# Gated cross-attention block followed by a gated feed-forward with quantized operands

A Trainium2 kernel in raw Bass, and a series of changes to it. Each change is traced through the code, then its result is given.

The kernel works through the rows in groups of 512. For each group it normalizes x, projects queries, keys and values from fp16 high and low parts, forms exponentials of the scores, multiplies by the values and adds the gated output to the residual. Each engine runs its own `body`, which finishes attention for group j while it prepares group i, and a feed-forward phase follows. PE writes projections to `pj`, scores to `spair` and value products to `obank` or `pj[2]`, while ACT and DVE read these PSUM banks and SP moves data by DMA. Counting semaphores such as `s_mm`, `exp_done`, `pv_mm`, `norm_done` and `x1_ready` order the engines and say when a bank or buffer may be reused.

## The inputs

The reference program's inputs, by name, type and shape:

~~~text
x: float32 [32, 256, 512]
ctx_1024: float32 [32, 256, 512]
g_xattn: float32 [1]
g_ffn: float32 [1]
L0_xattn_Wq: float32 [512, 512]
L0_xattn_bq: float32 [512]
L0_xattn_Wk: float32 [512, 512]
L0_xattn_bk: float32 [512]
L0_xattn_Wv: float32 [512, 512]
L0_xattn_bv: float32 [512]
L0_xattn_Wo: float32 [512, 512]
L0_xattn_bo: float32 [512]
L0_ffn_clip_x: float32 [1]
L0_ffn_clip_down: float32 [1]
L0_ffn_w_gate: float32 [1408, 512]
L0_ffn_w_up: float32 [1408, 512]
L0_ffn_w_down: float32 [512, 1408]
~~~

## The kernel

This version passes the check below. Parts that the changes do not touch are left out, as marked.

~~~python
from contextlib import ExitStack
import concourse.bass as bass
from concourse import mybir
F32 = mybir.dt.float32
F16 = mybir.dt.float16
I32 = mybir.dt.int32
BF16 = mybir.dt.bfloat16
ALU = mybir.AluOpType
ACT = mybir.ActivationFunctionType
AX_X = mybir.AxisListType.X
RMAX = bass.bass_isa.ReduceOp.max
P = 128
WS = 16.0
QMAX = 127.0
MAGIC = 1.5 * 2.0 ** 23
EPS = 1e-5
NEWTON = 3
RSQRT_BITS = 1597463007.0
HIST = ("hi", "lo")
def gated_block_kernel(nc, x, ctx, g_xattn, g_ffn, Wq, bq, Wk, bk, Wv, bv, Wo, bo,
                       clip_x, clip_down, w_gate, w_up, w_down, out):
    B, S, D = x.shape
    I = w_gate.shape[0]
    H = 16
    DK = D // H
    G = 2 * S
    NG = B * S // G
    NT = G // P
    KC = D // P
    HPC = P // DK
    IC = I // P
    KH = S // P
    NU = H * 2 // 2
    NGR = NU // 2
    assert G == 512 and KC == 4 and NT == 4 and I % P == 0 and KH == 2
    SC = WS * WS
    STK = 6 * 16
# ... lines 38 to 40 left out
    h_dram = nc.dram_tensor("h_spill", [NG, P, IC * G], F32, kind="Internal").ap()
    qk_dram = nc.dram_tensor("qk_spill", [KC, P, 4, G], F16, kind="Internal").ap()
    wgu_dram = nc.dram_tensor("wgu_turned", [P, 2 * (w_gate.shape[0] // P), x.shape[2]], BF16, kind="Internal").ap()
    wd_dram = nc.dram_tensor("wd_turned", [P, w_gate.shape[0] // P, x.shape[2]], BF16, kind="Internal").ap()
    es = ExitStack()
    with es:
        sem_names = {}
        def sem(name):
            return es.enter_context(nc.semaphore(name))
        def alloc(stack, name, shape, dt):
            return stack.enter_context(nc.sbuf_tensor(name, shape, dt))
# ... lines 52 to 61 left out
        def col(k):
            return small[:, k:k + 1]
# ... lines 64 to 125 left out
        pbs = [es.enter_context(nc.psum_tensor(f"bank{n}", [P, 512], F32)) for n in range(4, 8)]
        spair = [es.enter_context(nc.psum_tensor(f"spair{n}", [P, 2, 512], F32)) for n in range(2)]
# ... lines 128 to 135 left out
        const_done = sem("const_done")
        stack_ready = sem("stack_ready")
        w_in = [sem(f"w_in{n}") for n in range(4)]
        ones_ready = sem("ones_ready")
        w_hi = sem("w_hi")
        w_lo = sem("w_lo")
        w_turned = sem("w_turned")
        w_copied_v = sem("w_copied_v")
        w_copied_s = sem("w_copied_s")
        x_in = sem("x_in")
        c_in = sem("c_in")
        x_stats = sem("x_stats")
        x_mv = sem("x_mv")
        x_rstd = sem("x_rstd")
        var_eps = [sem("x_var_eps"), sem("x1_var_eps")]
        guessed = [sem("x_rstd_guessed"), sem("x1_rstd_guessed")]
        newton = [sem("x_newton"), sem("x1_newton")]
        x_norm = sem("x_norm")
        x_hi = sem("x_hi")
# ... lines 155 to 183 left out
        x1_ready = sem("x1_ready")
        x1_stored = sem("x1_stored")
        x1_stats = sem("x1_stats")
        x1_mv = sem("x1_mv")
        x1_rstd = sem("x1_rstd")
        x1_dev = sem("x1_dev")
        x1_max = sem("x1_max")
        x1_ends = sem("x1_ends")
        x1_far = sem("x1_far")
        x1_top_half = sem("x1_top_half")
        warm = sem("warm")
        m1_spread = sem("m1_spread")
        x0_mm = sem("x0_mm")
        bv_hi = sem("bv_hi")
        bv_lo = sem("bv_lo")
        bo_mm = sem("bo_mm")
        bo_ready = sem("bo_ready")
        fw_in = sem("fw_in")
        fw_max = sem("fw_max")
# ... lines 203 to 247 left out
        def wait(eng, sem, value, alone=False):
            if isinstance(value, int):
                if value > 0:
                    eng.wait_ge(sem, value)
                return
            eng.wait_ge(sem, value)
            if alone:
                eng.sem_inc(waits_passed, 1)
# ... lines 256 to 265 left out
        NPAIR = IC
        NPIECE = NPAIR + KC
        def piece_cols(k):
            return (2 * k, 2 * k + 2) if k < NPAIR else (2 * IC + k - NPAIR, 2 * IC + k - NPAIR + 1)
        def piece_loads(k):
            return 32 * min(k + 1, NPAIR) + 16 * max(k + 1 - NPAIR, 0)
        def piece_turns(k):
            return 32 * min(k + 1, NPAIR) + 48 * max(k + 1 - NPAIR, 0)
        def piece_rounds(k):
            return 2 * min(k + 1, NPAIR) + max(k + 1 - NPAIR, 0)
        def piece_tile(buf, a):
            return buf[:, a * D:a * D + D]
# ... lines 278 to 281 left out
        KEPT = 6
        NS = NG - KEPT
        ORDER = [NG - 6, NG - 5, NG - 2, NG - 1, NG - 4, NG - 3]
        hq = [w[:, :, :].rearrange("p t d -> p (t d)") for w in (wgT, wuT)]
        KEPT_H = [hk[:, :], yh[:, :], hb[:, 0, :], hb[:, 1, :], hres[:, 0, :], hres[:, 1, :]]
        def h_place(n, par):
            return KEPT_H[ORDER.index(n)] if isinstance(n, int) and n >= NS else hb[:, par, :]
        RING = [KEPT_H[0]] + KEPT_H[2:]
        def h_read(m):
            return KEPT_H[m] if m < KEPT else RING[(m - KEPT) % len(RING)]
        PIECES = [(0, 2), (2, 6), (6, IC)]
        def w_bank(u):
            return spair[(u // 2) % 2][:, u % 2, :] if u < 2 * KC else obank[:, :]
        def x0_bank(t):
            return (obank, *pj)[t]
        def x0_place(t):
            return xT[:, :, :, t * P:t * P + P].rearrange("p k s q -> p s k q")
        def x0_turned(t):
            return x0_bank(t)[:, :].bitcast(F16).rearrange("p (s k q) -> p s k q", s=2, k=KC)
        def by_vector(u):
            return u < 2 * KC and u % 2 == 0
        def copied(u):
            if u < 2 * KC:
                return u // 2 + 1
            return u - KC + 1
        def chunk_side(i, g):
            return (g % KC, g // KC) if i == 0 else (g // 2, g % 2)
        def halves_of(i, c):
            return KC + c + 1 if i == 0 else i * 8 + 2 * c + 2
        LAST = NG - 1
        def chunk_batch(j, g):
            return (g % KC, g // KC) if j == LAST else (g // 2, g % 2)
        def x1_bank(j, t):
            return pj[t % 2] if j == LAST else pj[t % 3]
        def pv_bank(j, g):
            return pj[2] if j == LAST and g % 2 == 1 else obank
        @block.sync
        def _(sp):
            sp.dma_start(xbuf[:, :, :], xg[0]).then_inc(x_in, 16)
            sp.dma_start(small[:, GX:GX + 1], g_xattn.partition_broadcast(P)).then_inc(small_in, 16)
            sp.dma_start(small[:, GF:GF + 1], g_ffn.partition_broadcast(P)).then_inc(small_in, 16)
            sp.dma_start(small[:, CX:CX + 1], clip_x.partition_broadcast(P)).then_inc(small_in, 16)
            sp.dma_start(small[:, CD:CD + 1], clip_down.partition_broadcast(P)).then_inc(small_in, 16)
            sp.dma_start(w_buf[0], w_nat[0]).then_inc(w_in[0], 16)
            sp.dma_start(w_buf[1], w_nat[1]).then_inc(w_in[1], 16)
            sp.dma_start(cbuf[:, :, :], cg[0]).then_inc(c_in, 16)
            for m in range(2, 4):
                sp.dma_start(w_buf[m], w_nat[m]).then_inc(w_in[m], 16)
            def load_x(n):
                wait(sp, x_hi, n * NT, alone=True)
                wait(sp, x_lo, n * NT, alone=True)
                sp.dma_start(xbuf[:, :, :], xg[n]).then_inc(x_in, 16)
            def load_c(n):
                wait(sp, c_hi, n * NT, alone=True)
                wait(sp, c_lo, n * NT, alone=True)
                sp.dma_start(cbuf[:, :, :], cg[n]).then_inc(c_in, 16)
            def turn_x(n):
                wait(sp, qk_mm, n * 8 if n != 1 else KC)
# ... lines 340 to 355 left out
            def stack(i, j, c):
                wait(sp, spilled[c], i * 16 + 16, alone=True)
                if j is not None:
                    wait(sp, s_mm, j * NU + 4 * c + 4, alone=True)
                heads = qk_dram[c].rearrange("(a r) k t -> r k a t", a=HPC)
                for quad, pick in ((0, (0, 2)), (1, (0, 3)), (2, (1, 2))):
# ... lines 362 to 364 left out
            def mrow(i):
                wait(sp, mT_ready, i + 1, alone=True)
                sp.dma_start(stacks[96:97, 0, :, :].rearrange("o h (r q) -> o (h r) q", q=P),
                             mT[:, :]).then_inc(mrow_in, 16)
            def load_res(j):
                wait(sp, x1_stored, j * 16, alone=True)
                wait(sp, x1_dev, j * NT, alone=True)
                sp.dma_start(xres[:, :, :], xg[j]).then_inc(res_in, 16)
            def store_x1(j):
                wait(sp, x1_ready, j * NT + NT, alone=True)
                sp.dma_start(og[j], xres[:, :, :]).then_inc(x1_stored, 16)
            load_x(1)
# ... lines 377 to 415 left out
            def body(i, j, par, more, first=False):
                mrow(j)
                if first:
                    stack(0, None, 2)
                    stack(0, None, 3)
                    load_c(2)
                    load_x(2)
                    wait(sp, w_hi, 1)
                    wait(sp, w_lo, 1)
                    load_res(0)
                else:
                    store_x1(j - 1)
                    store_piece(j - 1)
                load_piece(j)
                spill(i, 0)
                spill(i, 1)
                if not first:
                    load_res(j)
                stack(i, j, 0)
                stack(i, j, 1)
                if more > 0:
                    turn_c(i + 1, 1 - par)
                if more > 1:
                    load_c(i + 2)
                spill(i, 2)
                spill(i, 3)
                if more > 0:
                    turn_x(i + 1)
                stack(i, j, 2)
                stack(i, j, 3)
                if more > 1:
                    load_x(i + 2)
                turn_piece(j)
# ... lines 449 to 467 left out
            def load_f(n, par):
                wait(sp, f_top, 2 * (n - 1), alone=True)
                sp.dma_start(x2[:, par, :, :], og[n]).then_inc(f_in[par], 16)
            def store_h(n, par):
                wait(sp, h_done, (n + 1) * IC, alone=True)
                sp.dma_start(h_dram[n], hb[:, par, :]).then_inc(h_out[par], 16)
# ... lines 474 to 491 left out
            def load_res3(m):
                sp.dma_start(r3[m % 3], og[group_of[m]]).then_inc(r_in[m % 3], 16)
            def load_h(k):
                wait(sp, ht_done, k + 2 if k > 0 else 1)
                sp.dma_start(RING[k % len(RING)], h_dram[k]).then_inc(h_in[k % len(RING)], 16)
            def store_y(m):
                wait(sp, y_ready, (m + 1) * NT)
                sp.dma_start(og[group_of[m]], y3[m % 3]).then_inc(y_out[m % 3], 16)
            def store_y_tiles(m):
                for t in range(NT):
                    wait(sp, y_ready, m * NT + t + 1)
                    sp.dma_start(og[group_of[m]][:, t, :], y3[m % 3][:, t, :]).then_inc(y_out[m % 3], 16)
# ... lines 504 to 532 left out
            def low_c(n, t):
                wait(pool, c_hi, n * NT + t + 1)
                wait(pool, cT_in, n * 128)
                pool.tensor_tensor(cl[:, t, :], cbuf[:, t, :], ch[:, t, :], ALU.subtract).then_inc(c_lo, 1)
# ... lines 537 to 558 left out
            def x_rstds(n):
                root(n, 0)
# ... lines 561 to 567 left out
            def residual(j, t):
                wait(pool, res_in, j * 16 + 16)
                pool.tensor_tensor(xres[:, t, :], xres[:, t, :], tgbo[:, :], ALU.add).then_inc(res_bias, 1)
            def x1_rstds(j):
                root(j, 1)
# ... lines 573 to 588 left out
            def body(j, nxt):
                for g in range(NGR):
                    if nxt is not None:
                        if g < NT:
                            low_c(nxt, g)
                        else:
                            low_x(nxt, g - NT)
                    if g > 0:
                        o_low(j, g - 1)
                    if g == 2 and nxt is not None:
                        x_rstds(nxt)
                    if g >= NT:
                        residual(j, g - NT)
                o_low(j, NGR - 1)
                x1_rstds(j)
# ... lines 604 to 619 left out
        def _(act):
            def constants():
                act.wait_ge(small_in, 64)
                act.activation(small[:, TGX:TGX + 1], small[:, GX:GX + 1], ACT.Tanh).then_inc(tanh_done, 1)
                act.activation(small[:, TGF:TGF + 1], small[:, GF:GF + 1], ACT.Tanh).then_inc(tanh_done, 1)
                act.activation(small[:, EX:EX + 1], small[:, CX:CX + 1], ACT.Exp, scale=-1.0).then_inc(sig_exp, 1)
                act.activation(small[:, ED:ED + 1], small[:, CD:CD + 1], ACT.Exp, scale=-1.0).then_inc(sig_exp, 1)
            def high_c(n, t):
                if t == 0:
# ... lines 629 to 631 left out
            def high_x(n, t):
                wait(act, x_norm, n * NT + t + 1)
                if t == 0:
                    wait(act, xT_in, n * 128)
                act.activation(xh[:, t, :], xbuf[:, t, :], ACT.Copy).then_inc(x_hi, 1)
            def qk_high(i, g):
                c, w = chunk_side(i, g)
                wait(act, qk_mm, i * 8 + g + 1)
                wait(act, spilled[c], i * 16)
                act.activation(parts[:, c, 2 * w, :], pj[(g + 1) % 3][:, :], ACT.Identity,
                               bias=bqk[:, w, c:c + 1]).then_inc(qk_hi, 1)
            def v_copy(i, t):
                wait(act, v_mm, i * NT + t + 1)
                act.activation(v[:, t, :], pj[(2 + t) % 3][:, :], ACT.Copy, scale=1.0 / WS).then_inc(v_ready, 1)
            def exps(j, u):
                wait(act, s_mm, j * NU + u + 1)
                wait(act, pv_mm, j * NGR + u // 2 - 1 + 2)
                act.activation(pr[:, u % 4, :, :, :].rearrange("p a b q -> p (a b q)"),
                               spair[u % 2][:, :, :].rearrange("p a q -> p (a q)"), ACT.Exp,
                               scale=1.0 / (SC * float(DK) ** 0.5)).then_inc(exp_done, 1)
            def o_high(j, g):
                c, b = chunk_batch(j, g)
                wait(act, norm_done, j * NGR + g + 1)
                wait(act, v_mm, j * NT + NT)
                act.activation(oh[:, c, b * S:b * S + S], o32[:, g % 4, :], ACT.Copy).then_inc(o_hi, 1)
            def mT_copy(i):
                wait(act, mT_mm, i + 1)
                wait(act, mrow_in, i * 16)
                act.activation(mT[:, :], obank[0:H * 2 * KH, 0:P], ACT.Copy, scale=-1.0 / SC).then_inc(mT_ready, 1)
            act.dma_start(bqk[:, 0, :], bq.rearrange("(c p) -> p c", p=P), allow_slow_non_contiguous=True).then_inc(bias_in, 16)
            act.dma_start(bqk[:, 1, :], bk.rearrange("(c p) -> p c", p=P), allow_slow_non_contiguous=True).then_inc(bias_in, 16)
            act.dma_start(bqk[:, 2, :], bv.rearrange("(c p) -> p c", p=P), allow_slow_non_contiguous=True).then_inc(bias_in, 16)
            act.dma_start(tgbo[:, :], bo.partition_broadcast(P)).then_inc(bias_in, 16)
            def w_high(m):
                act.wait_ge(w_in[m], 16)
                wait(act, w_turned, 4 * m - 4)
                act.activation(w_hb[m % 2], w_buf[m], ACT.Copy, scale=WS).then_inc(w_hi, 1)
            def w_copy(u):
                wait(act, w_turned, u + 1)
                act.activation(wT[u // KC][:, u % KC, :, :].rearrange("p a e -> p (a e)"), w_bank(u).bitcast(F16),
                               ACT.Copy).then_inc(w_copied_s, 1)
            def x0_copy(t):
                wait(act, x0_mm, t + 1)
                act.activation(x0_place(t), x0_turned(t), ACT.Copy).then_inc(xT_in, 32)
# ... lines 676 to 715 left out
            def body(i, j, nxt):
                mT_copy(j)
                if i is not None:
                    qk_high(i, 0)
                exps(j, 0)
                exps(j, 1)
                if i is not None:
                    qk_high(i, 1)
                for g in range(NGR - 1):
                    exps(j, 2 * g + 2)
                    exps(j, 2 * g + 3)
                    if i is not None and g + 2 < 8:
                        qk_high(i, g + 2)
                    if g > 0:
                        o_high(j, g - 1)
                    if nxt is not None:
                        if g < NT:
                            high_c(nxt, g)
                        else:
                            high_x(nxt, g - NT)
                    if i is not None and g in (4, 5):
                        piece_round(j, g - 4)
                o_high(j, NGR - 2)
                if i is not None:
                    v_copy(i, 0)
                if nxt is not None:
                    high_x(nxt, NT - 1)
                o_high(j, NGR - 1)
                if i is not None:
                    for t in range(1, NT):
                        v_copy(i, t)
# ... lines 747 to 765 left out
            def x_round(n, r, par, t):
                x_spread(n, r, par, t)
                x_scale(n, par, t)
# ... lines 769 to 803 left out
        def _(dve):
# ... lines 805 to 807 left out
            def constants():
                dve.wait_ge(tanh_done, 2)
                dve.wait_ge(bias_in, 64)
                dve.tensor_scalar(small[:, TGX256:TGX256 + 1], small[:, TGX:TGX + 1], 1.0 / SC, None,
                                  ALU.mult).then_inc(const_done, 1)
                dve.tensor_scalar(tgbo[:, :], tgbo[:, :], small[:, TGX:TGX + 1], None, ALU.mult).then_inc(const_done, 1)
                dve.tensor_scalar(bqk[:, 0:2, :], bqk[:, 0:2, :], WS, None, ALU.mult).then_inc(const_done, 1)
                dve.tensor_scalar(small[:, TGX16:TGX16 + 1], small[:, TGX:TGX + 1], 1.0 / WS, None, ALU.mult).then_inc(const_done, 1)
                dve.wait_ge(sig_exp, 2)
# ... lines 817 to 826 left out
            def w_copy(u):
                wait(dve, w_turned, u + 1)
                dve.tensor_copy(wT[u // KC][:, u % KC, :, :].rearrange("p a e -> p (a e)"),
                                w_bank(u).bitcast(F16)).then_inc(w_copied_v, 1)
            def guess(n, which):
                src, moments = ((mv, x_mv), (mv2, x1_mv))[which]
                wait(dve, moments, n * NT + NT)
                dve.tensor_scalar(ve[:, which, :], src[:, :, 1], EPS, None, ALU.add).then_inc(var_eps[which], 1)
                wait(dve, var_eps[which], n + 1)
                dve.tensor_scalar(rt[:, which, :].bitcast(I32), ve[:, which, :].bitcast(I32), -0.5, RSQRT_BITS,
                                  ALU.mult, ALU.add).then_inc(guessed[which], 1)
            def x_tile_stats(n, t):
                wait(dve, x_in, n * 16 + 16)
                dve.bn_stats(bst[:, t, :], xbuf[:, t, :]).then_inc(x_stats, 1)
            def x_moments(n):
                for t in range(NT):
                    wait(dve, x_stats, n * NT + t + 1, alone=True)
                    dve.bn_aggr(mv[:, t, :], bst[:, t, :]).then_inc(x_mv, 1)
                guess(n, 0)
            def x_prep_stats(n):
                for t in range(NT):
                    x_tile_stats(n, t)
                x_moments(n)
# ... lines 850 to 855 left out
            def x_prep_norm(n):
                for t in range(NT):
                    x_norm_tile(n, t)
# ... lines 859 to 863 left out
            def norm(j, g):
                wait(dve, pv_mm, j * NGR + g + 1 + 2)
                if g >= 4:
                    wait(dve, o_hi, j * NGR + g - 3)
                    wait(dve, o_lo, j * NGR + g - 3)
                bank = pv_bank(j, g)
                dve.transpose(sT[:, :], bank[:, S:2 * S]).then_inc(sums_turned, 1)
                wait(dve, sums_turned, j * NGR + g + 1)
                dve.reciprocal(rT[:, :], sT[:, 0:S:32]).then_inc(recip_done, 1)
                wait(dve, recip_done, j * NGR + g + 1)
                dve.transpose(rs[:, g % 2, :].rearrange("p (b e) -> p b e", e=32),
                              rT[:, :].unsqueeze(2).to_broadcast([P, S // 32, 32])).then_inc(recip_spread, 1)
                wait(dve, recip_spread, j * NGR + g + 1)
                dve.tensor_tensor(o32[:, g % 4, :], bank[:, 0:S], rs[:, g % 2, :], ALU.mult).then_inc(norm_done, 1)
            def key_max(i, u):
                c, b, half = u // 4, (u // 2) % 2, u % 2
                h = HPC * c + 2 * half
                wait(dve, max_mm, i * NU + u + 1)
                dve.tensor_reduce(mx[:, h:h + 2, b, :], spair[u % 2][:, :, :].rearrange("p a (q k) -> p a q k", q=KH),
                                  AX_X, ALU.max).then_inc(max_done, 1)
            def value_bias():
                for c in range(KC):
                    dve.tensor_scalar(bvr[:, 0, c, :], ones32[:, :], bqk[:, 2, c:c + 1], None, ALU.mult).then_inc(bv_hi, 1)
                for c in range(KC):
                    wait(dve, bv_hi, c + 1)
# ... lines 889 to 894 left out
            def x1_tile(j, t):
                wait(dve, o_mm, j * NT + t + 1)
                wait(dve, res_bias, j * NT + t + 1)
                dve.scalar_tensor_tensor(out=xres[:, t, :], in0=x1_bank(j, t)[:, :],
                                         scalar=small[:, TGX256:TGX256 + 1], in1=xres[:, t, :],
                                         op0=ALU.mult, op1=ALU.add).then_inc(x1_ready, 1)
            def x1_tile_stats(j, t):
                wait(dve, x1_ready, j * NT + t + 1)
                dve.bn_stats(bst2[:, t, :], xres[:, t, :]).then_inc(x1_stats, 1)
            def x1_measure(j):
# ... lines 905 to 909 left out
                wait(dve, x1_rstd, j + 1)
                wait(dve, x1_mv, j * NT + NT)
                at = bass.ds(j * NT, NT)
                dve.scalar_tensor_tensor(out=shift2[:, at], in0=mv2[:, :, 0], scalar=-1.0, in1=r2[:, :],
                                         op0=ALU.mult, op1=ALU.mult)
                dve.tensor_copy(rstd2[:, at], r2[:, :])
            def x1_spread(j, t):
                dve.tensor_scalar(ndev[:, t, :], xres[:, t, :], mv2[:, t, 0:1], r2[:, t:t + 1],
                                  ALU.subtract, ALU.mult).then_inc(x1_dev, 1)
            def x1_top(j, half):
                at = bass.ds(j * NT + 2 * half, 2)
                wait(dve, x1_dev, j * NT + 2 * half + 2)
                op = dve.tensor_reduce(amax2[:, at], ndev[:, 2 * half:2 * half + 2, :], AX_X, ALU.max,
                                       apply_absolute_value=True)
                op.then_inc(x1_top_half if half == 0 else x1_max, 1)
            def x1_tile_ends(t):
                wait(dve, x1_ready, LAST * NT + t + 1)
                dve.tensor_reduce(xends[:, 0, t:t + 1], xres[:, t, :], AX_X, ALU.max).then_inc(x1_ends, 1)
                dve.tensor_reduce(xends[:, 1, t:t + 1], xres[:, t, :], AX_X, ALU.min).then_inc(x1_ends, 1)
            def x1_far_ends():
                wait(dve, x1_ends, 2 * NT)
                wait(dve, x1_mv, LAST * NT + NT)
                dve.tensor_tensor(xends[:, 0, :], xends[:, 0, :], mv2[:, :, 0], ALU.subtract).then_inc(x1_far, 1)
                dve.tensor_tensor(xends[:, 1, :], mv2[:, :, 0], xends[:, 1, :], ALU.subtract).then_inc(x1_far, 1)
                wait(dve, x1_far, 2)
                dve.tensor_tensor(xends[:, 0, :], xends[:, 0, :], xends[:, 1, :], ALU.max).then_inc(x1_far, 1)
            def x1_top_last():
                wait(dve, x1_far, 3)
                wait(dve, x1_rstd, LAST + 1)
                dve.tensor_tensor(amax2[:, LAST * NT:NG * NT], xends[:, 0, :], r2[:, :], ALU.mult).then_inc(x1_max, 1)
            def piece_max(k):
                a, b = piece_cols(k)
                wait(dve, fw_in, piece_loads(k))
                src = wf[:, 0:2 * D].rearrange("p (t d) -> p t d", d=D) if k < NPAIR else wf[:, :]
                dve.tensor_reduce(wsc[:, a:b], src, AX_X, ALU.max, apply_absolute_value=True).then_inc(fw_max, 1)
            def piece_scale(k):
                a, b = piece_cols(k)
# ... lines 947 to 950 left out
            def piece_int(k):
                n = 2 * D if k < NPAIR else I
                wait(dve, fw_round, piece_rounds(k))
                wait(dve, fw_turned, piece_turns(k - 1) if k > 0 else 0)
                dve.tensor_scalar(wi[:, 0:n], wf[:, 0:n], MAGIC, QMAX, ALU.subtract, ALU.min).then_inc(fw_top, 1)
                wait(dve, fw_top, k + 1)
                dve.tensor_scalar(wi[:, 0:n], wi[:, 0:n], -QMAX - 1.0, None, ALU.max).then_inc(fw_int, 1)
            x_prep_stats(0)
            def x0_copy(t):
                wait(dve, x0_mm, t + 1)
                dve.tensor_copy(x0_place(t), x0_turned(t)).then_inc(xT_in, 32)
# ... lines 962 to 993 left out
            def body(i, j, before, nxt):
# ... lines 995 to 999 left out
                for g in range(NGR - 1):
# ... lines 1001 to 1006 left out
                            x_tile_stats(nxt, 2 * g + 1)
                        if g == 1:
                            x_moments(nxt)
                        if g >= 3:
                            x_norm_tile(nxt, g - 3)
                    if before is not None:
                        if g < 2:
                            x1_spread(before, 2 * g)
                            x1_spread(before, 2 * g + 1)
                        if g in (1, 3):
                            x1_top(before, g // 2)
                    if i is not None:
                        if g == 3:
                            piece_max(j)
                            piece_scale(j)
                        if g == (6 if j < NPAIR else 5):
                            piece_int(j)
                    else:
                        if g == 3:
                            wait(dve, fw_scale, NPIECE)
# ... lines 1027 to 1058 left out
                    for t in range(2, NT):
                        x1_tile_ends(t)
                    x1_far_ends()
            body(1, 0, None, 2)
            for i in range(2, NG):
                body(i, i - 1, i - 2, i + 1 if i + 1 < NG else None)
            body(None, NG - 1, NG - 2, None)
            x1_top_last()
            dve.wait_ge(x1_max, NG)
            dve.wait_ge(x1_top_half, NG - 1)
            dve.tensor_reduce(small[:, M1:M1 + 1], amax2[:, :], AX_X, ALU.max).then_inc(m1_part, 1)
            dve.wait_ge(m1_part, 1)
            dve.wait_ge(diag_mm, 1)
            dve.tensor_scalar(diag[:, 0, :], id32[:, :], small[:, M1:M1 + 1], None, ALU.mult).then_inc(m1_part, 1)
            x1_shifts(NG - 1)
            dve.wait_ge(m1_spread, 1)
            dve.tensor_reduce(small[:, M1A:M1A + 1], pj[2][:, 0:P], AX_X, ALU.max).then_inc(m1_all, 1)
            dve.wait_ge(const_done, 8)
            dve.wait_ge(m1_all, 1)
# ... lines 1078 to 1084 left out
            def first_ints():
                for t in range(NT):
                    wait(dve, f_round, t + 1)
                    if t < NT - 1:
                        dve.tensor_scalar(xq[:, t, :], x2[:, 0, t, :], MAGIC, QMAX, ALU.subtract,
                                          ALU.min).then_inc(f_tile_top, 1)
                        wait(dve, f_tile_top, t + 1)
                        dve.tensor_scalar(xq[:, t, :], xq[:, t, :], -QMAX - 1.0, None, ALU.max).then_inc(f_tile_int, 1)
                    else:
                        dve.tensor_scalar(xq[:, t, :], x2[:, 0, t, :], MAGIC, QMAX, ALU.subtract,
                                          ALU.min).then_inc(f_top, 2)
                        wait(dve, f_top, 2)
                        dve.tensor_scalar(xq[:, t, :], xq[:, t, :], -QMAX - 1.0, None, ALU.max).then_inc(f_int, 1)
                wait(dve, f_turned, 2)
                dve.tensor_copy(xqT[:, 0, 2:4, :].rearrange("p a e -> p (a e)"), pj[1][:, :].bitcast(BF16)).then_inc(f_ready, 1)
            def f_limit(n, par, half, first=False):
                if half == 0:
                    if first:
                        wait(dve, f_turned, 2)
                    else:
                        wait(dve, f_dma, (n - 1) * 64)
                wait(dve, f_round, n * NT + 2 * half + 2)
                part = slice(2 * half, 2 * half + 2)
                dve.tensor_scalar(xq[:, part, :], x2[:, par, part, :], MAGIC, QMAX, ALU.subtract,
                                  ALU.min).then_inc(f_top, 1)
            def f_floor(n, half):
                wait(dve, f_top, n * 2 + half + 1)
                part = slice(2 * half, 2 * half + 2)
                dve.tensor_scalar(xq[:, part, :], xq[:, part, :], -QMAX - 1.0, None, ALU.max).then_inc(f_int, 1)
            def h_tile(n, par, t):
                k = par * IC + t
# ... lines 1116 to 1120 left out
            def h_measure(n, par, t):
                wait(dve, h_done, n * IC + t + 1)
                dve.tensor_reduce(amaxh[:, bass.ds(n * IC + t, 1)], h_place(n, par)[:, t * G:t * G + G], AX_X,
                                  ALU.max, apply_absolute_value=True).then_inc(h_max, 1)
            def group(n, par, r, nxt, first=False):
                wait(dve, h_out[par], r * 16)
# ... lines 1127 to 1182 left out
        def _(pe):
# ... lines 1184 to 1186 left out
            def w_piece(u):
# ... lines 1188 to 1196 left out
                for s, src in enumerate((w_hb[m % 2], w_lb[m % 2])):
                    for t in range(NT):
                        last = pe.transpose(dst[:, s * D + t * P:s * D + t * P + P],
                                            src[:, t, k * P:k * P + P], id16[:, :])
                last.then_inc(w_turned, 1)
            def x0_piece(t):
                wait(pe, x_hi, t + 1)
                wait(pe, x_lo, t + 1)
                for s, part in enumerate((xh, xl)):
                    for k in range(KC):
                        last = pe.transpose(x0_turned(t)[:, s, k, :], part[:, t, k * P:k * P + P], id16[:, :])
                last.then_inc(x0_mm, 1)
            for t in range(NT):
                x0_piece(t)
            for u in range(KC):
                w_piece(u)
            def three(dst, pairs, first=0, end=KC):
# ... lines 1214 to 1219 left out
                return last
            def qk(i, g, par, before=None, part=None):
                c, w = chunk_side(i, g)
                src = (xT, cT[:, par, :, :, :])[w]
                if c == 0 and w == 0:
                    wait(pe, xT_in, i * 128 + 128)
                if c == 0 and w == 1:
                    wait(pe, cT_in, i * 128 + 128)
                if i == 0 and c == 0:
                    wait(pe, w_copied_v, copied(KC * w + KC - 2))
                    wait(pe, w_copied_s, copied(KC * w + KC - 1))
                if g >= 3:
                    wait(pe, qk_lo, i * 8 + g - 2)
                elif before is not None:
                    wait(pe, x1_ready, before * NT + 2 + g)
                elif i > 0:
                    wait(pe, v_ready, i * NT)
                pairs = [([wT[w][:, k, s, c * P:c * P + P] for s in range(2)], [src[:, k, s, :] for s in range(2)])
                         for k in range(KC)]
                dst = pj[(g + 1) % 3][:, :]
                if part == 0:
                    three(dst, pairs, 0, KC // 2)
                elif part == 1:
                    three(dst, pairs, KC // 2, KC).then_inc(qk_mm, 1)
                else:
                    three(dst, pairs).then_inc(qk_mm, 1)
            def vproj(i, t, par):
                if t < 3:
                    wait(pe, qk_lo, i * 8 + (8, 6, 7)[t])
                else:
                    wait(pe, v_ready, i * NT + 1)
                three(pj[(2 + t) % 3][:, :],
                      [([cT[:, par, k, s, t * P:t * P + P] for s in range(2)], [wT[2][:, k, s, :] for s in range(2)])
                       for k in range(KC)]).then_inc(v_mm, 1)
            def oproj(j, t, i):
                if j == LAST and t < 2:
                    wait(pe, o_hi, j * NGR + KC)
                    wait(pe, o_lo, j * NGR + KC)
                else:
                    wait(pe, o_hi, j * NGR + NGR)
                    wait(pe, o_lo, j * NGR + NGR)
                if j == LAST:
                    wait(pe, x1_ready, j * NT + t - 1 if t >= 2 else j * NT)
                elif t < 3:
                    wait(pe, v_ready, i * NT + 2 + t)
                else:
                    wait(pe, x1_ready, j * NT + 1)
                three(x1_bank(j, t)[:, :],
                      [([w_[:, k, t * P:t * P + P] for w_ in (oh, ol)], [wT[3][:, k, s, :] for s in range(2)])
                       for k in range(KC)]).then_inc(o_mm, 1)
            def max_pair(i, m):
                c, b = m // 2, m % 2
                if b == 0:
                    wait(pe, qk_hi, halves_of(i, c))
                if m > 0:
                    wait(pe, max_done, i * NU + 2 * m)
                else:
                    wait(pe, exp_done, i * NU)
                for qh in range(KH):
                    for a in range(HPC):
                        rows = slice(DK * a, DK * a + DK)
                        last = pe.matmul(spair[a // 2][:, a % 2, qh * S:qh * S + S],
                                         parts[rows, c, 0, b * S + qh * P:b * S + qh * P + P],
                                         parts[rows, c, 2, b * S:b * S + S], start=True, stop=True)
                        if qh == KH - 1 and a % 2 == 1:
                            last.then_inc(max_mm, 1)
            def turn_max(i):
                wait(pe, max_done, i * NU + NU, alone=True)
                wait(pe, norm_done, i * NGR, alone=True)
                pe.transpose(obank[0:H * 2 * KH, 0:P], mx[:, :, :, :].rearrange("p h b q -> p (h b q)"),
                             id32[:, :]).then_inc(mT_mm, 1)
            def score(j, u):
                (c, b), half = chunk_batch(j, u // 2), u % 2
                if u == 0:
                    wait(pe, mrow_in, j * 16 + 16)
                if b == 0 and half == 0:
                    wait(pe, stacked[c], (j + 1) * STK)
                if u >= 2:
                    wait(pe, exp_done, j * NU + u - 1)
                else:
                    wait(pe, max_done, j * NU + 15 + u)
                for a in range(2):
                    h = HPC * c + 2 * half + a
                    for kh in range(KH):
                        last = pe.matmul(spair[u % 2][:, a, kh * S:kh * S + S],
                                         kst[:, h, b * S + kh * P:b * S + kh * P + P],
                                         qst[:, h, b * S:b * S + S], start=True, stop=True)
                last.then_inc(s_mm, 1)
            def pv(j, g):
                c, b = chunk_batch(j, g)
                bank = pv_bank(j, g)
                wait(pe, exp_done, j * NU + 2 * g + 2, alone=True)
                if g == 0:
                    wait(pe, v_ready, j * NT + NT, alone=True)
                    wait(pe, mT_ready, j + 1, alone=True)
                elif j < LAST:
                    wait(pe, norm_done, j * NGR + g, alone=True)
                elif g == 1:
                    wait(pe, x1_ready, j * NT)
                else:
                    wait(pe, norm_done, j * NGR + g - 1)
                for ones in (False, True):
                    for kh in range(KH):
                        for a in range(HPC):
                            h = HPC * c + a
                            at = S if ones else 0
                            last = pe.matmul(bank[DK * a:DK * a + DK, at:at + S],
                                             onesP[:, :] if ones else v[:, 2 * b + kh, DK * h:DK * h + DK],
                                             pr[:, (2 * g + a // 2) % 4, a % 2, kh, :],
                                             start=(kh == 0), stop=(kh == KH - 1))
                last.then_inc(pv_mm, 1)
            qk(0, 0, 0)
            for u in range(KC, 2 * KC):
# ... lines 1333 to 1357 left out
            def body(i, j, par, before):
                if j == 0:
                    turn_max(0)
                if i is not None:
                    qk(i, 0, par, before)
                if j > 0:
                    turn_max(j)
                if i is not None:
                    qk(i, 1, par, before)
                score(j, 0)
                score(j, 1)
                if i is not None:
                    qk(i, 2, par, before, part=0)
                for g in range(NGR - 1):
                    score(j, 2 * g + 2)
                    pv(j, g)
                    score(j, 2 * g + 3)
                    if i is not None and g + 2 < 8:
                        qk(i, g + 2, par, before, part=1 if g == 0 else None)
                    if i is None and g == NGR - 2:
                        oproj(j, 0, None)
                if i is not None:
                    vproj(i, 0, par)
                    max_pair(i, 0)
                pv(j, NGR - 1)
                if i is not None:
                    for t in range(1, NT):
                        vproj(i, t, par)
                        max_pair(i, t)
                for t in range(NT) if i is not None else range(1, NT):
                    oproj(j, t, i)
                    if i is not None:
                        max_pair(i, NT + t)
# ... lines 1391 to 1395 left out
            for c in range(KC):
                last = pe.matmul(obank[:, c * P:c * P + P], ones32[:, :], diag[:, c, :], start=True, stop=True)
            last.then_inc(diag_mm, 1)
            pe.wait_ge(x1_ready, NG * NT)
            pe.wait_ge(m1_part, 2)
            pe.matmul(pj[2][:, 0:P], ones32[:, :], diag[:, 0, :], start=True, stop=True).then_inc(m1_spread, 1)
            def first_turn():
                for t in range(NT):
# ... lines 1404 to 1407 left out
                    for s in range(2):
# ... lines 1409 to 1412 left out
                        if t == NT - 1:
                            last.then_inc(f_turned, 1)
            def gate_up(n, par, t, first):
                k = par * IC + t
# ... lines 1417 to 1422 left out
                for s, w in enumerate((wgT, wuT)):
                    if s == 1:
                        wait(pe, h_done, n * IC + t - 1)
                    for kc in range(KC):
                        last = pe.matmul(spair[k % 2][:, s, :], w[:, t, kc * P:kc * P + P], xqT[:, par, kc, :],
                                         start=(kc == 0), stop=(kc == KC - 1))
                    last.then_inc(gu_mm, 1)
            def group(n, par, first=False):
                for t in range(IC):
                    gate_up(n, par, t, first)
# ... lines 1433 to 1462 left out
_INS = ['x', 'ctx_1024', 'g_xattn', 'g_ffn', 'L0_xattn_Wq', 'L0_xattn_bq', 'L0_xattn_Wk', 'L0_xattn_bk',
        'L0_xattn_Wv', 'L0_xattn_bv', 'L0_xattn_Wo', 'L0_xattn_bo', 'L0_ffn_clip_x', 'L0_ffn_clip_down',
        'L0_ffn_w_gate', 'L0_ffn_w_up', 'L0_ffn_w_down']
def kernel(**inputs):
# ... lines 1467 to 1472 left out
    for name in _INS:
        a = _np.ascontiguousarray(inputs[name])
        arrays[f"in_{name}_dram"] = a
        args.append(nc.dram_tensor(f"in_{name}_dram", a.shape, _mybir.dt.from_np(a.dtype), kind="ExternalInput").ap())
    shape = _np.shape(inputs['x'])
    out = nc.dram_tensor("out_0_dram", shape, _mybir.dt.float32, kind="ExternalOutput").ap()
# ... lines 1479 to 1482 left out
~~~

## The check

Each version is built for the chip and then run in the instruction-level simulator with its race detector on. The run must end, and the outputs must be finite and agree with the reference within bounds. A version can fail by a data race (a PSUM bank conflict among them), a semaphore race, a deadlock, NaN or inf, wrong values, a read of memory that it has not written, or a refusal by the build. The simulator fills memory that was never written with NaN and refuses most reads of bytes that still belong to an earlier tile.

## Change 1, to the kernel above

~~~diff
--- before.py
+++ after.py
@@ -142,6 +142,7 @@
         w_turned = sem("w_turned")
         w_copied_v = sem("w_copied_v")
         w_copied_s = sem("w_copied_s")
+        x0_in = [sem(f"x0_in{t}") for t in range(NT)]
         x_in = sem("x_in")
         c_in = sem("c_in")
         x_stats = sem("x_stats")
@@ -317,16 +318,21 @@
             return pj[2] if j == LAST and g % 2 == 1 else obank
         @block.sync
         def _(sp):
-            sp.dma_start(xbuf[:, :, :], xg[0]).then_inc(x_in, 16)
-            sp.dma_start(small[:, GX:GX + 1], g_xattn.partition_broadcast(P)).then_inc(small_in, 16)
-            sp.dma_start(small[:, GF:GF + 1], g_ffn.partition_broadcast(P)).then_inc(small_in, 16)
-            sp.dma_start(small[:, CX:CX + 1], clip_x.partition_broadcast(P)).then_inc(small_in, 16)
-            sp.dma_start(small[:, CD:CD + 1], clip_down.partition_broadcast(P)).then_inc(small_in, 16)
+            for t in range(NT):
+                sp.dma_start(xbuf[:, t, :], xg[0][:, t, :]).then_inc(x0_in[t], 16)
             sp.dma_start(w_buf[0], w_nat[0]).then_inc(w_in[0], 16)
             sp.dma_start(w_buf[1], w_nat[1]).then_inc(w_in[1], 16)
             sp.dma_start(cbuf[:, :, :], cg[0]).then_inc(c_in, 16)
             for m in range(2, 4):
                 sp.dma_start(w_buf[m], w_nat[m]).then_inc(w_in[m], 16)
+            sp.dma_start(small[:, GX:GX + 1], g_xattn.partition_broadcast(P)).then_inc(small_in, 16)
+            sp.dma_start(small[:, GF:GF + 1], g_ffn.partition_broadcast(P)).then_inc(small_in, 16)
+            sp.dma_start(small[:, CX:CX + 1], clip_x.partition_broadcast(P)).then_inc(small_in, 16)
+            sp.dma_start(small[:, CD:CD + 1], clip_down.partition_broadcast(P)).then_inc(small_in, 16)
+            sp.dma_start(bqk[:, 0, :], bq.rearrange("(c p) -> p c", p=P), allow_slow_non_contiguous=True).then_inc(bias_in, 16)
+            sp.dma_start(bqk[:, 1, :], bk.rearrange("(c p) -> p c", p=P), allow_slow_non_contiguous=True).then_inc(bias_in, 16)
+            sp.dma_start(bqk[:, 2, :], bv.rearrange("(c p) -> p c", p=P), allow_slow_non_contiguous=True).then_inc(bias_in, 16)
+            sp.dma_start(tgbo[:, :], bo.partition_broadcast(P)).then_inc(bias_in, 16)
             def load_x(n):
                 wait(sp, x_hi, n * NT, alone=True)
                 wait(sp, x_lo, n * NT, alone=True)
@@ -658,10 +664,6 @@
                 wait(act, mT_mm, i + 1)
                 wait(act, mrow_in, i * 16)
                 act.activation(mT[:, :], obank[0:H * 2 * KH, 0:P], ACT.Copy, scale=-1.0 / SC).then_inc(mT_ready, 1)
-            act.dma_start(bqk[:, 0, :], bq.rearrange("(c p) -> p c", p=P), allow_slow_non_contiguous=True).then_inc(bias_in, 16)
-            act.dma_start(bqk[:, 1, :], bk.rearrange("(c p) -> p c", p=P), allow_slow_non_contiguous=True).then_inc(bias_in, 16)
-            act.dma_start(bqk[:, 2, :], bv.rearrange("(c p) -> p c", p=P), allow_slow_non_contiguous=True).then_inc(bias_in, 16)
-            act.dma_start(tgbo[:, :], bo.partition_broadcast(P)).then_inc(bias_in, 16)
             def w_high(m):
                 act.wait_ge(w_in[m], 16)
                 wait(act, w_turned, 4 * m - 4)
@@ -836,7 +838,10 @@
                 dve.tensor_scalar(rt[:, which, :].bitcast(I32), ve[:, which, :].bitcast(I32), -0.5, RSQRT_BITS,
                                   ALU.mult, ALU.add).then_inc(guessed[which], 1)
             def x_tile_stats(n, t):
-                wait(dve, x_in, n * 16 + 16)
+                if n == 0:
+                    wait(dve, x0_in[t], 16)
+                else:
+                    wait(dve, x_in, n * 16)
                 dve.bn_stats(bst[:, t, :], xbuf[:, t, :]).then_inc(x_stats, 1)
             def x_moments(n):
                 for t in range(NT):
~~~

The change splits the first load of xbuf into four tile loads with their own x0_in semaphores, moves the small loads later, and issues the bias loads from SP instead of ACT. Two things are to be checked: whether every wait on x_in matches a count without the first group, and whether each reader of small, bqk and tgbo still runs after its load has landed.

Each of the four first loads fills one `xbuf[:, t, :]` and raises its own `x0_in[t]` by 16. `x_tile_stats(0, t)` reads only that tile and waits for `x0_in[t]` at 16, the full count of its one DMA. From group 1 on, `load_x(n)` raises `x_in` by 16, and the wait is now `n * 16`: group 1 asks for 16, which `load_x(1)` gives, and group n asks for the sum of n loads. `load_x(n)` still waits for `x_hi` and `x_lo` at `n * NT` before it overwrites `xbuf`. The counts agree.

The four `small` loads raise `small_in` to 64, and ACT's `constants` waits for 64 before its `Tanh` and `Exp` reads. The four bias loads raise `bias_in` to 64, and DVE's `constants` waits for 64 before it scales `tgbo` and `bqk`. The ACT copies of these loads are removed, so each byte is loaded once and 64 still means that all four have landed. The diff touches no wait on `small_in`, `bias_in` or `const_done`, so later readers stay ordered as before. SP issues all eight ahead of its first wait, in `load_x(1)`, so nothing holds them back.

Verdict: it passes the check.

Result: the version passed the check.

## Change 2, to the kernel above

This one passes the check and is taken as given; later changes start from it.

~~~diff
--- before.py
+++ after.py
@@ -190,6 +190,7 @@
         x1_max = sem("x1_max")
         x1_ends = sem("x1_ends")
         x1_far = sem("x1_far")
+        exp_part = sem("exp_part")
         x1_top_half = sem("x1_top_half")
         warm = sem("warm")
         m1_spread = sem("m1_spread")
@@ -313,6 +314,11 @@
             return (g % KC, g // KC) if j == LAST else (g // 2, g % 2)
         def x1_bank(j, t):
             return pj[t % 2] if j == LAST else pj[t % 3]
+        def score_place(j, u):
+            return 2 if j == LAST and u < 12 and u % 3 == 2 else u % 3 if j == LAST and u < 12 else u % 2
+        def score_bank(j, u, a):
+            k = score_place(j, u)
+            return pj[a][:, :] if k == 2 else spair[k][:, a, :]
         def pv_bank(j, g):
             return pj[2] if j == LAST and g % 2 == 1 else obank
         @block.sync
@@ -646,8 +652,14 @@
             def exps(j, u):
                 wait(act, s_mm, j * NU + u + 1)
                 wait(act, pv_mm, j * NGR + u // 2 - 1 + 2)
+                k = score_place(j, u)
+                if k == 2:
+                    for a in range(2):
+                        act.activation(pr[:, u % 4, a, :, :].rearrange("p b q -> p (b q)"), pj[a][:, :], ACT.Exp,
+                                       scale=1.0 / (SC * float(DK) ** 0.5)).then_inc((exp_part, exp_done)[a], 1)
+                    return
                 act.activation(pr[:, u % 4, :, :, :].rearrange("p a b q -> p (a b q)"),
-                               spair[u % 2][:, :, :].rearrange("p a q -> p (a q)"), ACT.Exp,
+                               spair[k][:, :, :].rearrange("p a q -> p (a q)"), ACT.Exp,
                                scale=1.0 / (SC * float(DK) ** 0.5)).then_inc(exp_done, 1)
             def o_high(j, g):
                 c, b = chunk_batch(j, g)
@@ -1252,6 +1264,8 @@
                       [([cT[:, par, k, s, t * P:t * P + P] for s in range(2)], [wT[2][:, k, s, :] for s in range(2)])
                        for k in range(KC)]).then_inc(v_mm, 1)
             def oproj(j, t, i):
+                if j == LAST:
+                    wait(pe, exp_done, j * NU + 12)
                 if j == LAST and t < 2:
                     wait(pe, o_hi, j * NGR + KC)
                     wait(pe, o_lo, j * NGR + KC)
@@ -1294,14 +1308,19 @@
                     wait(pe, mrow_in, j * 16 + 16)
                 if b == 0 and half == 0:
                     wait(pe, stacked[c], (j + 1) * STK)
-                if u >= 2:
+                if j == LAST and u == 2:
+                    wait(pe, x1_ready, LAST * NT)
+                elif j == LAST and 3 <= u < 14:
+                    wait(pe, exp_done, j * NU + u - 2)
+                    wait(pe, exp_part, (u - 2 + 3 - 2) // 3)
+                elif u >= 2:
                     wait(pe, exp_done, j * NU + u - 1)
                 else:
                     wait(pe, max_done, j * NU + 15 + u)
                 for a in range(2):
                     h = HPC * c + 2 * half + a
                     for kh in range(KH):
-                        last = pe.matmul(spair[u % 2][:, a, kh * S:kh * S + S],
+                        last = pe.matmul(score_bank(j, u, a)[:, kh * S:kh * S + S],
                                          kst[:, h, b * S + kh * P:b * S + kh * P + P],
                                          qst[:, h, b * S:b * S + S], start=True, stop=True)
                 last.then_inc(s_mm, 1)
@@ -1309,6 +1328,8 @@
                 c, b = chunk_batch(j, g)
                 bank = pv_bank(j, g)
                 wait(pe, exp_done, j * NU + 2 * g + 2, alone=True)
+                if j == LAST:
+                    wait(pe, exp_part, min((2 * g + 2) // 3, 4))
                 if g == 0:
                     wait(pe, v_ready, j * NT + NT, alone=True)
                     wait(pe, mT_ready, j + 1, alone=True)
@@ -1368,14 +1389,21 @@
                 score(j, 1)
                 if i is not None:
                     qk(i, 2, par, before, part=0)
-                for g in range(NGR - 1):
+                if j == LAST:
+                    score(j, 2)
+                    for g in range(NGR - 1):
+                        score(j, 2 * g + 3)
+                        pv(j, g)
+                        if 2 * g + 4 < NU:
+                            score(j, 2 * g + 4)
+                        if g == NGR - 2:
+                            oproj(j, 0, None)
+                for g in range(NGR - 1) if j < LAST else ():
                     score(j, 2 * g + 2)
                     pv(j, g)
                     score(j, 2 * g + 3)
                     if i is not None and g + 2 < 8:
                         qk(i, g + 2, par, before, part=1 if g == 0 else None)
-                    if i is None and g == NGR - 2:
-                        oproj(j, 0, None)
                 if i is not None:
                     vproj(i, 0, par)
                     max_pair(i, 0)
~~~

## Change 3, on top of change 2

~~~diff
--- before.py
+++ after.py
@@ -142,6 +142,7 @@
         w_turned = sem("w_turned")
         w_copied_v = sem("w_copied_v")
         w_copied_s = sem("w_copied_s")
+        x0_in = [sem(f"x0_in{t}") for t in range(NT)]
         x_in = sem("x_in")
         c_in = sem("c_in")
         x_stats = sem("x_stats")
@@ -191,7 +192,6 @@
         x1_ends = sem("x1_ends")
         x1_far = sem("x1_far")
         exp_part = sem("exp_part")
-        x1_top_half = sem("x1_top_half")
         warm = sem("warm")
         m1_spread = sem("m1_spread")
         x0_mm = sem("x0_mm")
@@ -323,16 +323,21 @@
             return pj[2] if j == LAST and g % 2 == 1 else obank
         @block.sync
         def _(sp):
-            sp.dma_start(xbuf[:, :, :], xg[0]).then_inc(x_in, 16)
-            sp.dma_start(small[:, GX:GX + 1], g_xattn.partition_broadcast(P)).then_inc(small_in, 16)
-            sp.dma_start(small[:, GF:GF + 1], g_ffn.partition_broadcast(P)).then_inc(small_in, 16)
-            sp.dma_start(small[:, CX:CX + 1], clip_x.partition_broadcast(P)).then_inc(small_in, 16)
-            sp.dma_start(small[:, CD:CD + 1], clip_down.partition_broadcast(P)).then_inc(small_in, 16)
+            for t in range(NT):
+                sp.dma_start(xbuf[:, t, :], xg[0][:, t, :]).then_inc(x0_in[t], 16)
             sp.dma_start(w_buf[0], w_nat[0]).then_inc(w_in[0], 16)
             sp.dma_start(w_buf[1], w_nat[1]).then_inc(w_in[1], 16)
             sp.dma_start(cbuf[:, :, :], cg[0]).then_inc(c_in, 16)
             for m in range(2, 4):
                 sp.dma_start(w_buf[m], w_nat[m]).then_inc(w_in[m], 16)
+            sp.dma_start(small[:, GX:GX + 1], g_xattn.partition_broadcast(P)).then_inc(small_in, 16)
+            sp.dma_start(small[:, GF:GF + 1], g_ffn.partition_broadcast(P)).then_inc(small_in, 16)
+            sp.dma_start(small[:, CX:CX + 1], clip_x.partition_broadcast(P)).then_inc(small_in, 16)
+            sp.dma_start(small[:, CD:CD + 1], clip_down.partition_broadcast(P)).then_inc(small_in, 16)
+            sp.dma_start(bqk[:, 0, :], bq.rearrange("(c p) -> p c", p=P), allow_slow_non_contiguous=True).then_inc(bias_in, 16)
+            sp.dma_start(bqk[:, 1, :], bk.rearrange("(c p) -> p c", p=P), allow_slow_non_contiguous=True).then_inc(bias_in, 16)
+            sp.dma_start(bqk[:, 2, :], bv.rearrange("(c p) -> p c", p=P), allow_slow_non_contiguous=True).then_inc(bias_in, 16)
+            sp.dma_start(tgbo[:, :], bo.partition_broadcast(P)).then_inc(bias_in, 16)
             def load_x(n):
                 wait(sp, x_hi, n * NT, alone=True)
                 wait(sp, x_lo, n * NT, alone=True)
@@ -652,14 +657,8 @@
             def exps(j, u):
                 wait(act, s_mm, j * NU + u + 1)
                 wait(act, pv_mm, j * NGR + u // 2 - 1 + 2)
-                k = score_place(j, u)
-                if k == 2:
-                    for a in range(2):
-                        act.activation(pr[:, u % 4, a, :, :].rearrange("p b q -> p (b q)"), pj[a][:, :], ACT.Exp,
-                                       scale=1.0 / (SC * float(DK) ** 0.5)).then_inc((exp_part, exp_done)[a], 1)
-                    return
                 act.activation(pr[:, u % 4, :, :, :].rearrange("p a b q -> p (a b q)"),
-                               spair[k][:, :, :].rearrange("p a q -> p (a q)"), ACT.Exp,
+                               spair[u % 2][:, :, :].rearrange("p a q -> p (a q)"), ACT.Exp,
                                scale=1.0 / (SC * float(DK) ** 0.5)).then_inc(exp_done, 1)
             def o_high(j, g):
                 c, b = chunk_batch(j, g)
@@ -848,7 +847,10 @@
                 dve.tensor_scalar(rt[:, which, :].bitcast(I32), ve[:, which, :].bitcast(I32), -0.5, RSQRT_BITS,
                                   ALU.mult, ALU.add).then_inc(guessed[which], 1)
             def x_tile_stats(n, t):
-                wait(dve, x_in, n * 16 + 16)
+                if n == 0:
+                    wait(dve, x0_in[t], 16)
+                else:
+                    wait(dve, x_in, n * 16)
                 dve.bn_stats(bst[:, t, :], xbuf[:, t, :]).then_inc(x_stats, 1)
             def x_moments(n):
                 for t in range(NT):
@@ -928,12 +930,11 @@
             def x1_spread(j, t):
                 dve.tensor_scalar(ndev[:, t, :], xres[:, t, :], mv2[:, t, 0:1], r2[:, t:t + 1],
                                   ALU.subtract, ALU.mult).then_inc(x1_dev, 1)
-            def x1_top(j, half):
-                at = bass.ds(j * NT + 2 * half, 2)
-                wait(dve, x1_dev, j * NT + 2 * half + 2)
-                op = dve.tensor_reduce(amax2[:, at], ndev[:, 2 * half:2 * half + 2, :], AX_X, ALU.max,
-                                       apply_absolute_value=True)
-                op.then_inc(x1_top_half if half == 0 else x1_max, 1)
+            def x1_top(j):
+                at = bass.ds(j * NT, NT)
+                wait(dve, x1_dev, j * NT + NT)
+                dve.tensor_reduce(amax2[:, at], ndev[:, :, :], AX_X, ALU.max,
+                                  apply_absolute_value=True).then_inc(x1_max, 1)
             def x1_tile_ends(t):
                 wait(dve, x1_ready, LAST * NT + t + 1)
                 dve.tensor_reduce(xends[:, 0, t:t + 1], xres[:, t, :], AX_X, ALU.max).then_inc(x1_ends, 1)
@@ -1025,8 +1026,8 @@
                         if g < 2:
                             x1_spread(before, 2 * g)
                             x1_spread(before, 2 * g + 1)
-                        if g in (1, 3):
-                            x1_top(before, g // 2)
+                        if g == 4:
+                            x1_top(before)
                     if i is not None:
                         if g == 3:
                             piece_max(j)
@@ -1077,7 +1078,6 @@
             body(None, NG - 1, NG - 2, None)
             x1_top_last()
             dve.wait_ge(x1_max, NG)
-            dve.wait_ge(x1_top_half, NG - 1)
             dve.tensor_reduce(small[:, M1:M1 + 1], amax2[:, :], AX_X, ALU.max).then_inc(m1_part, 1)
             dve.wait_ge(m1_part, 1)
             dve.wait_ge(diag_mm, 1)
~~~

The change loads the first xbuf group tile by tile under x0_in, moves the small loads, adds bias loads on SP, merges the x1_top halves into one reduction, and returns exps to a single activation on spair. Two things are to be checked: whether x1_max alone orders all writes of amax2 before its final reduction, and whether exps matches the banks score writes and the exp_part counts PE waits for.

`x1_top` now raises `x1_max` once per group. The `body` calls pass `before` values from 0 to NG - 2, and `x1_top_last` adds one, so `dve.wait_ge(x1_max, NG)` covers every write of `amax2`. The first place holds.

`exps` reads `spair[u % 2]`, while `score(LAST, 2)` writes `pj[0]` and `pj[1]` and `score(LAST, 3)` writes `spair[0]`; `exp_part` is raised nowhere. That is a real fault, but it needs group LAST.

The bias loads decide earlier. SP gains four DMAs into `bqk` and `tgbo`, yet the ACT block of the version it starts from keeps its own four, beginning with `act.dma_start(bqk[:, 0, :], bq.rearrange("(c p) -> p c", p=P)`. Both queues write the same bytes at startup, and neither waits on `bias_in` between them. The Trainium skill's DMA page gives only a waited completion semaphore as order between DMAs. `bias_in` now totals 128, so `dve.wait_ge(bias_in, 64)` can pass on a mixture, and a late copy can overwrite the `bqk` that DVE has already scaled by `WS`. The two writes of `bqk` race.

Verdict: it fails with a data race.

Result: the version failed with a data race.

~~~text
RaceCondition: Single-core race (core 0)
WRITE(bqk) without proper synchronization with prior op WRITE(bqk) that updates bias_in to 16, but this WRITE only waited on bias_in >= 0. Both are SDMA packets (numbered per (queue, engine) ring, over the whole run, in the order their producers registered them): prior is packets on HWDGE queue of Activation (qActDynamicHW) engines 0,1,2,3,4,5,6,7,8,9,10,11,12,13,14,15 (#0 on engine 0); current is packets on HWDGE queue of SP (qSPDynamicHW) engines 0,1,2,3,4,5,6,7,8,9,10,11,12,13,14,15 (#13 on engine 0): different DMA queues, and nothing but a waited semaphore orders packets across queues. Rem [cut]
[cut]
~~~

## Change 4, on top of change 2

~~~diff
--- before.py
+++ after.py
@@ -1264,8 +1264,6 @@
                       [([cT[:, par, k, s, t * P:t * P + P] for s in range(2)], [wT[2][:, k, s, :] for s in range(2)])
                        for k in range(KC)]).then_inc(v_mm, 1)
             def oproj(j, t, i):
-                if j == LAST:
-                    wait(pe, exp_done, j * NU + 12)
                 if j == LAST and t < 2:
                     wait(pe, o_hi, j * NGR + KC)
                     wait(pe, o_lo, j * NGR + KC)
@@ -1404,6 +1402,8 @@
                     score(j, 2 * g + 3)
                     if i is not None and g + 2 < 8:
                         qk(i, g + 2, par, before, part=1 if g == 0 else None)
+                    if i is None and g == NGR - 2:
+                        oproj(j, 0, None)
                 if i is not None:
                     vproj(i, 0, par)
                     max_pair(i, 0)
~~~

The change removes the last group's wait on exp_done from oproj and adds a guarded call of oproj(j, 0, None) to the loop that serves the earlier groups. Two things are to be checked: whether PE's remaining waits before oproj cover all reads of pj[0] and pj[1] by exps, and whether oproj still runs exactly once for tile 0 of each group.

In the last group's loop, iteration g = 6 issues `score(LAST, 15)`, then `pv(LAST, 6)`, and then `oproj(j, 0, None)`, since 2g + 4 = 16 is not below `NU`. Score 15 waits for `exp_done` at `j * NU + 14`, and `pv(LAST, 6)` waits for the same count and for `exp_part` at min(14 // 3, 4) = 4. Tiles 2, 5, 8 and 11 are the only ones in `pj[0]` and `pj[1]`. Four steps of `exp_part` cover their `pj[0]` reads, and a count of 14 includes tile 11's step, the twelfth, for `pj[1]`. The removed wait for `j * NU + 12` asked for less than PE has already waited for, and tiles from 12 on use `spair`.

The added call stands in the loop over `range(NGR - 1) if j < LAST else ()`, under `if i is None and g == NGR - 2`. When i is given, the guard is false and the closing loop takes t from 0 to 3. In group LAST that loop is empty, the other loop calls `oproj` for tile 0 once, and the closing loop starts at 1. Tile 0 is written once per group.

Verdict: it passes the check.

Result: the version passed the check.
